# A change to a kernel

A Trainium2 kernel in raw Bass. Each change is traced through the code before it is run; then its result is given, and at the end why.

## The inputs

From the reference program:

~~~python
kernel_name = 'mk_xattn_ffn_d1_seqx_r4_6728f7'
~~~

The reference program's inputs, by name, type and shape:

~~~text
x: float32 [4, 1024, 256]
ctx_1024: float32 [4, 64, 256]
L0_xattn_Wq: float32 [256, 256]
L0_xattn_bq: float32 [256]
L0_xattn_Wk: float32 [256, 256]
L0_xattn_bk: float32 [256]
L0_xattn_Wv: float32 [256, 256]
L0_xattn_bv: float32 [256]
L0_ffn_gate_w: float32 [256, 8]
L0_ffn_w1: float32 [8, 256, 1024]
L0_ffn_w2: float32 [8, 1024, 256]
~~~

## The kernel

This version passes the check below. Parts that the changes do not touch are left out, as marked.

~~~python
from contextlib import ExitStack
import concourse.bass as bass
from concourse import mybir
F32 = mybir.dt.float32
F32R = mybir.dt.float32r
F16 = mybir.dt.float16
I32 = mybir.dt.int32
I16 = mybir.dt.int16
ALU = mybir.AluOpType
ACT = mybir.ActivationFunctionType
AX = mybir.AxisListType
P = 128
EPS = 1e-5
def wait_count(eng, sem, n):
    if isinstance(n, int) and n <= 0:
        return
    eng.wait_ge(sem, n)
def build(nc, x, xT, ctxT_in, Wq, WkT, Wv, WvT, bv, small, w1, w2, out):
    B, T, C = x.shape
    S = ctxT_in.shape[1] // B
    E, _, H = w1.shape
    CAP = 2 * T // E
    TC = T // P
    NC = B * TC
    KC = C // P
    HC = H // P
    GT = 4
    NG = NC // GT
    GB = TC // GT
# ... lines 30 to 37 left out
    assert NB == NU * NL and SL == 32
    BITS, RB = 15, 3
    KT = 2 ** RB - 1
    ROUNDS = BITS // RB
    HB = B // 2
    EX = E + 1
# ... lines 44 to 49 stand in the diff
    xn_dram = nc.dram_tensor("xn_rows", (B * T, CX), F32, kind="Internal").ap()
    x_v = x.rearrange("b (p c) d -> b p c d", c=TC)
    out_v = out.rearrange("b (p c) d -> p b c d", c=TC)
    xn_v = xn_dram.rearrange("(b p c) d -> p b c d", b=B, c=TC)
    out_rows = out.rearrange("b t d -> (b t) d")
    with ExitStack() as stack:
        def sb(name, shape, dt):
            return stack.enter_context(nc.sbuf_tensor(name, shape, dt))
        def sem(name):
            return stack.enter_context(nc.semaphore(name))
        bank = [stack.enter_context(nc.psum_tensor(f"bank{i}", [P, 512], F32)) for i in range(4)]
        wide = stack.enter_context(nc.psum_tensor("wide", [P, 4, 512], F32))
        bank += [wide[:, i] for i in range(4)]
        identf = sb("identf", [P, P], F32)
        onesb = sb("onesb", [P, P], F16)
        before = sb("before", [P, P], F16)
        ones_row = sb("ones_row", [1, P], F32)
# ... lines 67 to 71 left out
        neghalf = sb("neghalf", [P, NC], F32)
# ... lines 73 to 81 left out
        bv_ext = sb("bv_ext", [1, VX], F32)
        ctxT = sb("ctxT", [P, KC, B * S], F32)
        wkT = sb("wkT", [P, KC, C], F32)
        wvT = sb("wvT", [P, KC, VX], F32)
        kT = sb("kT", [P, KC, B * S], F32)
        qk = sb("qk", [P, KC, B, SX], F32)
        qk_bias = sb("qk_bias", [P, B, S], F32)
        v_sb = sb("v_sb", [S, B, VX], F32)
        v_odd = sb("v_odd", [P, B // 2, VX], F32)
        x_all = sb("x_all", [P, B, TC, CX], F32)
        st1 = sb("st1", [P, GT, 6], F32)
        mv1 = sb("mv1", [P, GT, 2], F32)
        ve1 = sb("ve1", [P, NC], F32)
        raw = sb("raw", [P, 4, KC, GP], F32)
        w1raw = raw[:, 0:2].rearrange("p a k n -> p (a k n)").rearrange("p (k h) -> p k h", k=KC)
        w2raw = raw[:, 2:4].rearrange("p a k n -> p (a k n)").rearrange("p (j d) -> p j d", j=HC)
        assert KC * H == 2 * KC * GP and HC * C == 2 * KC * GP
        rs1 = sb("rs1", [P, NC], F32)
        ysb = [sb(f"ysb{g}", [P, NL, C], F32) for g in range(NU)]
        assert NL == GT
        sq = ysb[0]
# ... lines 103 to 109 stand in the diff
        ve2 = sb("ve2", [P, NC], F32)
        rs2 = sb("rs2", [P, NC], F32)
        nb2 = sb("nb2", [P, NC], F32)
        gmax = sb("gmax", [P, NC], F32)
        gsum = sb("gsum", [P, NC], F32)
        prob = sb("prob", [P, B, TC, E], F32)
# ... lines 116 to 151 left out
        x_loaded = [sem(f"x_loaded{g}") for g in range(NG)]
        xT_loaded = [sem(f"xT_loaded{g}") for g in range(NG)]
        wq_summed = sem("wq_summed")
        wq_ready = sem("wq_ready")
        consts = sem("consts")
        bits_set = sem("bits_set")
        folded = sem("folded")
        kT0_ready = sem("kT0_ready")
        kT1_ready = sem("kT1_ready")
        gate_ready = sem("gate_ready")
        qk_ready = sem("qk_ready")
# ... lines 163 to 169 stand in the diff
        scored = sem("scored")
        score_ready = sem("score_ready")
        max_ready = sem("max_ready")
        exp_done = sem("exp_done")
        prb_turned = sem("prb_turned")
        prbT_ready = sem("prbT_ready")
        attended = sem("attended")
        rinv_ready = sem("rinv_ready")
# ... lines 178 to 184 stand in the diff
        rows_stored = sem("rows_stored")
        rows_added = sem("rows_added")
# ... lines 187 to 192 stand in the diff
        key_ready = sem("key_ready")
        found_ready = [sem(f"found_ready{h}") for h in range(2)]
        cand_ready = [sem(f"cand_ready{h}") for h in range(2)]
        over_ready = [[sem(f"over_ready{h}_{b}") for b in range(HB)] for h in range(2)]
# ... lines 197 to 211 left out
        raw_loaded = sem("raw_loaded")
# ... lines 213 to 226 left out
        bank_done = sem("bank_done")
        y_ready = sem("y_ready")
        dve_passed = sem("dve_passed")
        pe_passed = sem("pe_passed")
# ... lines 231 to 245 stand in the diff
            return bank[h][:, 0:HB * (KT + 1) * E].rearrange("p (b n) -> p b n", b=HB)
        def bases(i, n):
            return bank[2 + 2 * i][:, 0:n * 2 * B].rearrange("p (e m b) -> p e m b", e=n, m=2)
        def half(ap, h):
            return ap[:, h * HB:(h + 1) * HB]
        def columns_of(ap, g):
            return ap[:, bass.ts(g, GT)]
        def xcols(g):
            return x_all[:].rearrange("p b c d -> p (b c) d")[:, bass.ts(g, GT), 0:C]
        def extra_cols(g):
            return x_all[:].rearrange("p b c d -> p (b c) d")[:, bass.ts(g, GT), C:CX]
        def run_experts(eng, body):
            with eng.Fori(0, E - 1) as e:
                body(e, False)
            body(E - 1, True)
        block = stack.enter_context(nc.Block())
        @block.sync
        def _(sp):
            x_g = x.rearrange("b (p q c) d -> p b q c d", q=GB, c=GT)
            xT_g = xT.rearrange("(k p) b n -> p k b n", p=P)
            sp.dma_start(wkT[:], WkT.rearrange("(k p) d -> p k d", p=P)).then_inc(kv_loaded, 16)
            sp.dma_start(wq_sb[:], Wq.rearrange("(k p) d -> p k d", p=P)).then_inc(q_loaded, 16)
            def load_turned(g):
                sp.dma_start(raw[:, g % 4], xT_g[:, :, g // GB, g % GB * GP:(g % GB + 1) * GP]).then_inc(xT_loaded[g], 16)
            for g in range(NG):
                if g < 4:
# ... lines 272 to 293 stand in the diff
            def load_next(e, last):
                if not last:
                    sp.wait_ge(w2_split, HC * (e + 1))
                    sp.dma_start(w1raw[:], w1_v[:, e + 1]).then_inc(raw_loaded, 16)
                    sp.dma_start(w2raw[:], w2_v[:, e + 1]).then_inc(raw_loaded, 16)
            w1_v = w1.rearrange("e (k p) h -> p e k h", p=P)
            w2_v = w2.rearrange("e (k p) d -> p e k d", p=P)
            run_experts(sp, load_next)
        @block.gpsimd
        def _(pool):
            pool.memset(identf[:], 0.0).then_inc(bits_set, 1)
# ... lines 305 to 311 stand in the diff
            pool.memset(go_on[:], 1.0).then_inc(bits_set, 1)
            pool.wait_ge(bits_set, 3)
            pool.affine_select(out=identf[:], in_=identf[:], compare_op=ALU.not_equal, fill=1.0, base=0,
                               pattern=[[-1, P]], channel_multiplier=1).then_inc(consts, 1)
            pool.affine_select(out=before[:], in_=before[:], compare_op=ALU.is_gt, fill=0.0, base=0,
                               pattern=[[1, P]], channel_multiplier=-1).then_inc(consts, 1)
            pool.memset(onesb[:], 1.0).then_inc(consts, 1)
            pool.memset(floor_[:], 0).then_inc(consts, 1)
            pool.memset(go_on[:, :, :, :, 0:1], 0.0).then_inc(consts, 1)
            pool.iota(step_wide[:], [[0, ROUNDS], [1, KT + 1], [0, E]], base=0, channel_multiplier=0).then_inc(consts, 1)
            pool.iota(slot_no[:], [[1, SL], [0, TC]], base=0, channel_multiplier=0).then_inc(consts, 1)
            pool.iota(block_no[:], [[1, NB], [0, TC]], base=0, channel_multiplier=0).then_inc(consts, 1)
# ... lines 324 to 341 stand in the diff
                    at = bass.IndirectOffsetOnAxis(ap=gidx[:, g * NL + i:g * NL + i + 1], axis=0)
                    pool.indirect_dma_start(out=xg[g][:, i, :], out_offset=None, in_=xn_dram,
                                            in_offset=at).then_inc(gathered[g], 16)
            def scatter(g, e):
                for i in range(NL):
                    pool.wait_ge(y_ready, NL * (NU * e + g) + i + 1)
                    keep_wait(pool, pool_passed)
                    at = bass.IndirectOffsetOnAxis(ap=sidx[:, g * NL + i:g * NL + i + 1], axis=0)
                    pool.indirect_dma_start(out=out_rows, out_offset=at, in_=ysb[g][:, i, :], in_offset=None,
                                            compute_op=ALU.add).then_inc(rows_added, 16)
# ... lines 352 to 368 left out
            pool.wait_ge(rows_stored, 16 * NG)
# ... lines 370 to 372 left out
        def _(act):
            act.dma_start(ctxT[:], ctxT_in.rearrange("(k p) s -> p k s", p=P)).then_inc(kv_loaded, 16)
            act.dma_start(small_sb[:], small).then_inc(small_loaded, 16)
            act.dma_start(wvT[:, :, 0:C], WvT.rearrange("(k p) d -> p k d", p=P)).then_inc(v_loaded, 16)
            act.dma_start(wv_sb[:], Wv.rearrange("(k p) d -> p k d", p=P)).then_inc(v_loaded, 16)
            act.dma_start(bv_ext[:, 0:C], bv.rearrange("(a d) -> a d", a=1)).then_inc(v_loaded, 16)
            def keys():
                act.wait_ge(small_loaded, 16)
                act.wait_ge(folded, 1)
                act.activation(kT[:, 0], bank[3][:, 0:256], ACT.Identity, bias=bk_sb[:, 0:1]).then_inc(kT0_ready, 1)
            def folded_keys():
                act.wait_ge(folded, 4)
                act.activation(qk[:, :, :, 0:S], wide[:, 0].rearrange("p (k b s) -> p k b s", k=KC, b=B),
# ... lines 386 to 427 stand in the diff
                m, rs = columns_of(nb2, g), columns_of(rs2, g)
                for i in range(GT):
                    a = act.activation(xcols(g)[:, i, :], xcols(g)[:, i, :], ACT.Identity, bias=m[:, i:i + 1],
                                       scale=rs[:, i:i + 1])
# ... lines 432 to 438 stand in the diff
                normalise(g)
            act.activation(warm[:], neghalf[:, 0:1], ACT.Gelu)
            def w1_part(j, n):
                act.activation(w1hi[:, j], w1raw[:, :, bass.ts(j, P)], ACT.Copy).then_inc(w1_hi, 1)
            def w2_part(j, n):
                act.activation(w2hi[:, j], w2raw[:, j], ACT.Copy).then_inc(w2_hi, 1)
            act.wait_ge(raw_loaded, 32)
# ... lines 446 to 449 left out
            def x_part(g, k, n, src=2):
                act.wait_ge(xg_turned, n)
                act.activation(xhi[g][:, k], bank[src][:], ACT.Copy).then_inc(x_hi, 1)
            def gelu(s, n):
# ... lines 454 to 456 left out
                act.activation(hraw[s % 2][:], bank[s % 2][:], ACT.Gelu).then_inc(gelu_done, 1)
            def y_rows(g, e):
# ... lines 459 to 461 left out
                for i in range(NL):
                    if i % 2 == 0:
                        act.wait_ge(bank_done, (NL // 2) * (NU * e + g) + i // 2 + 1)
                    act.activation(ysb[g][:, i, :], bank[4 + 2 * g + i // 2][:, (i % 2) * C:(i % 2 + 1) * C],
                                       ACT.Copy, scale=pcol[g][:, i:i + 1]).then_inc(y_ready, 1)
# ... lines 467 to 470 left out
            def expert(e, last):
                for s in range(ST):
# ... lines 473 to 479 left out
                    if s == HC - 1 and not last:
                        act.wait_ge(raw_loaded, 32 * (e + 2))
# ... lines 482 to 495 left out
        def _(pe):
            def turn(dst, src, ident=identf):
                return pe.transpose(dst, src, ident[:])
            pe.wait_ge(kv_loaded, 32)
            for m in range(KC):
# ... lines 501 to 503 left out
                t.then_inc(folded, 1)
            pe.wait_ge(consts, N_CONST)
            pe.wait_ge(small_loaded, 16)
            for k in range(KC):
                t = pe.matmul(wide[:, 2, 0:E], inv_c[:], gate_sb[:, k, :], start=(k == 0), stop=(k == KC - 1))
            t.then_inc(folded, 1)
            def folded_keys():
                pe.wait_ge(kT0_ready, 1)
                pe.wait_ge(kT1_ready, 1)
                pe.wait_ge(wq_ready, KC)
                for m in range(KC):
                    for k in range(KC):
                        t = pe.matmul(wide[:, 0, m * 256:(m + 1) * 256], wq_sb[:, k, m * P:(m + 1) * P], kT[:, k, :],
                                      start=(k == 0), stop=(k == KC - 1))
                t.then_inc(folded, 1)
                for k in range(KC):
# ... lines 520 to 525 stand in the diff
                    for k in range(KC):
                        pe.matmul(wide[:, 2, 16 + r * EX:16 + (r + 1) * EX], wv_sb[:, k, r * P:(r + 1) * P],
                                  qk[:, k, 0, S:SX], start=(k == 0), stop=(k == KC - 1))
                for k in range(KC):
# ... lines 530 to 586 stand in the diff
                        pe.wait_ge(over_ready[h][b], r + 1)
                        for c in range(TC):
                            t = pe.matmul(counts(h)[:, b, E:], onesb[:], over[:, h * HB + b, c, :],
                                          start=(c == 0), stop=(c == TC - 1))
                    t.then_inc(counted[h], 1)
            def rank_bases(i, lo, hi):
                pe.wait_ge(summed, i + 1)
                sums = upto[:, lo:hi, :, :, TC - 1]
                o = bases(i, hi - lo)
# ... lines 596 to 672 left out
        def _(dve):
            dve.wait_ge(q_loaded, 16)
            dve.tensor_reduce(wq_mean[:], wq_sb[:], AX.X, ALU.add).then_inc(wq_summed, 1)
            dve.wait_ge(wq_summed, 1)
            dve.tensor_scalar(wq_mean[:], wq_mean[:], 1.0 / C, None, ALU.mult).then_inc(wq_summed, 1)
            dve.wait_ge(wq_summed, 2)
            for k in range(KC):
                dve.tensor_scalar(wq_sb[:, k], wq_sb[:, k], wq_mean[:, k:k + 1], None, ALU.subtract).then_inc(wq_ready, 1)
            dve.wait_ge(small_loaded, 16)
            dve.wait_ge(folded, 2)
            dve.tensor_scalar(kT[:, 1], wide[:, 3, 0:256], bk_sb[:, 1:2], None, ALU.add).then_inc(kT1_ready, 1)
            dve.wait_ge(folded, 3)
            for k in range(KC):
                dve.tensor_tensor(qk[:, k, :, S:S + E], gate_sb[:, k].unsqueeze(1).to_broadcast([P, B, E]),
                                  wide[:, 2, 0:E].unsqueeze(1).to_broadcast([P, B, E]),
                                  ALU.subtract).then_inc(gate_ready, 1)
            dve.wait_ge(consts, N_CONST)
            for r in range(ROUNDS):
                dve.tensor_scalar(step_wide[:, r], step_wide[:, r], BITS - RB * (r + 1), None,
# ... lines 692 to 762 stand in the diff
                full = [P, HB, KT + 1, E]
                dve.tensor_tensor(half(cand, h), half(floor_, h).unsqueeze(2).to_broadcast(full),
                                  step_bits[:, bass.ds(r, 1)].to_broadcast(full), ALU.bitwise_or).then_inc(cand_ready[h], 1)
            def compare(h, b, n):
                dve.wait_ge(cand_ready[h], n + 1)
                dve.tensor_tensor(
                    half(over, h)[:, b].rearrange("p c (k e) -> p c k e", k=KT),
                    half(key, h)[:, b].unsqueeze(2).to_broadcast([P, TC, KT, E]),
                    half(cand, h)[:, b, 1:].unsqueeze(1).to_broadcast([P, TC, KT, E]), ALU.is_ge).then_inc(over_ready[h][b], 1)
            def keep_reached(h, n):
                dve.wait_ge(counted[h], n + 1)
                dve.scalar_tensor_tensor(out=half(reached, h).rearrange("p b k e -> p b (k e)"), in0=counts(h),
                                         scalar=float(CAP), in1=half(cand, h).rearrange("p b k e -> p b (k e)"),
                                         op0=ALU.is_ge, op1=ALU.mult).then_inc(reached_ready[h], 1)
# ... lines 777 to 788 left out
            def bisect(n0):
# ... lines 790 to 796 left out
                assert (ROUNDS - 1) % UR == 0
# ... lines 798 to 804 left out
                compare(1, HB - 1, last)
                raise_floor(0, last)
                dve.wait_ge(floor_ready[0], last + 1)
            def end_half_1(last):
# ... lines 809 to 815 stand in the diff
                              ALU.bitwise_and).then_inc(key_parts, 1)
            for h in range(2):
                dve.memset(counts(h)[:, :, 0:E], float(T))
            dve.wait_ge(bits_ready, ROUNDS + 1)
# ... lines 820 to 826 left out
            for b in range(B):
                t = dve.tensor_tensor(above_found[:, b], upper[:, b], floor_[:, b].unsqueeze(1).to_broadcast([P, TC, E]),
# ... lines 829 to 835 left out
            dve.scalar_tensor_tensor(out=flat(above_found[:]), in0=flat(above_found[:]), scalar=float(2 ** BITS),
                                     in1=flat(lower[:]), op0=ALU.mult, op1=ALU.add).then_inc(key_parts, 1)
# ... lines 838 to 843 left out
            def place_chosen(i, lo, hi):
# ... lines 845 to 851 left out
                def rows(ap):
                    return ap[:, lo:hi].rearrange("p e m b c -> p (e m b) c")
                dve.wait_ge(masks, 2 * (i + 1))
                dve.tensor_tensor_scan(flat(upto), go_on[:, 0:n].rearrange("p e m b c -> p (e m b c)"), flat(mask), 0.0,
                                       ALU.mult, ALU.add).then_inc(summed, 1)
                dve.wait_ge(summed, i + 1)
                dve.wait_ge(ranked, i + 1)
                dve.tensor_tensor(rows(place), rows(upto),
                                  bases(i, n).rearrange("p e m b -> p (e m b)").unsqueeze(2).to_broadcast([P, n * 2 * B, TC]),
                                  ALU.add).then_inc(placed, 1)
                dve.wait_ge(placed, 3 * i + 1)
                dve.tensor_tensor(flat(place), flat(place), flat(mask), ALU.mult).then_inc(placed, 1)
# ... lines 864 to 867 left out
                dve.scalar_tensor_tensor(out=slots(slot_any), in0=pl[:, :, 0], scalar=-1.0, in1=pl[:, :, 1],
                                         op0=ALU.add, op1=ALU.add).then_inc(placed, 1)
# ... lines 870 to 878 left out
            def token_numbers(e):
                dve.wait_ge(tok_found, e + 1)
                dve.tensor_tensor(tok_val[:], in_block[:], tok_no[:].unsqueeze(1).to_broadcast([P, B, NB, TC]),
                                  ALU.mult).then_inc(tok_ready, 1)
# ... lines 883 to 887 left out
            def index_list(e):
                dve.wait_ge(listed, e + 1)
                for b in range(B):
                    at = slice(b * SL, (b + 1) * SL)
                    dve.tensor_scalar(gidx[at, :], bank[3][at, b * NB:(b + 1) * NB], float(b * T), None,
                                      ALU.add).then_inc(gidx_ready, 1)
            def x_rest_part(g, k, n, src=2):
                dve.wait_ge(x_hi, n)
                dve.tensor_tensor(xlo[g][:, k], bank[src][:], xhi[g][:, k].bitcast(F32), ALU.subtract).then_inc(x_split, 1)
            def prob_column(g, e):
                dve.tensor_copy(pcol[g][:].unsqueeze(2), xg[g][:, :, C:C + E][:, :, bass.ds(e, 1)]).then_inc(pcol_ready, 1)
            def split_h(s, n):
# ... lines 900 to 902 left out
                dve.tensor_tensor(hlo[s % 4][:], hraw[s % 2][:], hhi[s % 4][:].bitcast(F32),
                                  ALU.subtract).then_inc(h_split, 1)
            def w1_rest(j, n):
                dve.wait_ge(w1_hi, n + 1)
                dve.tensor_tensor(w1lo[:, j], w1raw[:, :, bass.ts(j, P)], w1hi[:, j].bitcast(F32),
                                  ALU.subtract).then_inc(w1_split, 1)
# ... lines 909 to 975 left out
def layout(inputs):
# ... lines 977 to 981 left out
    B, T, C = x.shape
    KC, TC = C // P, T // P
# ... lines 984 to 1013 left out
~~~

## The check

Each version is built for the chip and then run in the instruction-level simulator with its race detector on. The run must end, and the outputs must be finite and agree with the reference within bounds. A version can fail by a data race, a semaphore race, a deadlock, NaN or inf, wrong values, a read of memory that it has not written, or a refusal by the build. The simulator fills memory that was never written with NaN and refuses most reads of bytes that still belong to an earlier tile.

## Change 1, to the kernel above

~~~diff
--- before.py
+++ after.py
@@ -44,6 +44,8 @@
     SX = S + EX
     CX = C + EX
     VX = CX + 1
+    CS = int(C ** 0.5)
+    assert CS * CS == C and CS & (CS - 1) == 0
     GP = GT * P
     assert UB == HB and NU == 2
     assert KC == 2 and UT == 512 and B * S == 2 * P and NC * E == 256
@@ -103,7 +105,7 @@
         score = [sb(f"score{i}", [P, GT, S], F32) for i in range(2)]
         nmax = [sb(f"nmax{i}", [P, GT], F32) for i in range(2)]
         prb = [sb(f"prb{i}", [P, GT, S], F32) for i in range(2)]
-        prbT = sb("prbT", [S, GT * P], F32)
+        prbT = [sb(f"prbT{i}", [S, GT * P], F32) for i in range(2)]
         rinv = sb("rinv", [P, GT], F32)
         logits = sb("logits", [P, NC, E], F32)
         ss2 = sb("ss2", [P, NC], F32)
@@ -163,7 +165,7 @@
         qk_bias_ready = sem("qk_bias_ready")
         wvT_ready = sem("wvT_ready")
         v_ready = sem("v_ready")
-        v_moved = sem("v_moved")
+        v_moved = [sem(f"v_moved{q}") for q in range(B // 2)]
         stats1 = sem("stats1")
         var1 = sem("var1")
         rstd1 = sem("rstd1")
@@ -178,7 +180,7 @@
         extra_ready = sem("extra_ready")
         x1_ready = sem("x1_ready")
         squared = sem("squared")
-        ve2_ready = sem("ve2_ready")
+        var2 = sem("var2")
         rstd2 = sem("rstd2")
         nb2_ready = sem("nb2_ready")
         xn2_ready = sem("xn2_ready")
@@ -187,6 +189,7 @@
         settled = sem("settled")
         xn_stored = sem("xn_stored")
         soft = sem("soft")
+        normed = sem("normed")
         gexp = sem("gexp")
         bits_ready = sem("bits_ready")
         key_parts = sem("key_parts")
@@ -231,15 +234,16 @@
         pool_passed = sem("pool_passed")
         def keep_wait(eng, passed):
             eng.sem_inc(passed, 1)
-        LAST = 4
         N_CONST = 15
-        def active(j, stage):
-            return 0 <= j - stage < NG
-        def run_steps(eng, body, after={}):
-            for j in range(NG + LAST):
-                body(j)
-                if j in after:
-                    after[j]()
+        REST = 2
+        def rows_of(g):
+            return x_all[:].rearrange("p b c d -> p (b c) d")[:, bass.ts(g, GT), :]
+        def mean_cols(lo, hi):
+            return x_all[:].rearrange("p b c d -> p (b c) d")[:, lo:hi, C + E:CX]
+        def gate_cols(lo, hi):
+            return x_all[:].rearrange("p b c d -> p (b c) d")[:, lo:hi, C:C + E]
+        def attended_bank(g, i):
+            return bank[i] if g == NG - 1 else wide[:, i]
         def score_bank(g):
             return bank[g % 2][:, 0:GT * SX].rearrange("p (i s) -> p i s", i=GT)
         def counts(h):
@@ -272,22 +276,24 @@
                     load_turned(g)
                 sp.dma_start(xcols(g), x_g[:, g // GB, g % GB]).then_inc(x_loaded[g], 16)
             out_g = out.rearrange("b (p q c) d -> p b q c d", q=GB, c=GT)
-            def step(j):
-                if active(j, 1) and j - 1 + 4 < NG:
-                    sp.wait_ge(scored, j)
-                    load_turned(j - 1 + 4)
-                if active(j, 4):
-                    g = j - 4
-                    sp.wait_ge(x1_ready, GT * (g + 1))
-                    sp.dma_start(out_g[:, g // GB, g % GB], xcols(g)).then_inc(rows_stored, 16)
-            def odd_values():
-                sp.wait_ge(v_ready, 2)
-                sp.dma_start(v_sb[:, 1:B:2, :], v_odd[S:P]).then_inc(v_moved, 16)
-            def first_weights():
-                sp.wait_ge(scored, NG)
-                sp.dma_start(w1raw[:], w1[0].rearrange("(k p) h -> p k h", p=P)).then_inc(raw_loaded, 16)
-                sp.dma_start(w2raw[:], w2[0].rearrange("(k p) d -> p k d", p=P)).then_inc(raw_loaded, 16)
-            run_steps(sp, step, {2: odd_values, NG + 1: first_weights})
+            def move_odd(q):
+                sp.wait_ge(v_ready, 2 * (q + 1))
+                sp.dma_start(v_sb[:, 2 * q + 1:2 * q + 2, :], v_odd[S:P, q:q + 1]).then_inc(v_moved[q], 16)
+            def store_rows(g):
+                sp.wait_ge(x1_ready, GT * (g + 1))
+                sp.dma_start(out_g[:, g // GB, g % GB], xcols(g)).then_inc(rows_stored, 16)
+            for g in range(4, NG):
+                sp.wait_ge(scored, g - 3)
+                load_turned(g)
+                if g == 5:
+                    move_odd(0)
+            move_odd(1)
+            for g in range(NG):
+                if g == NG - 3:
+                    sp.wait_ge(scored, NG)
+                    sp.dma_start(w1raw[:], w1[0].rearrange("(k p) h -> p k h", p=P)).then_inc(raw_loaded, 16)
+                    sp.dma_start(w2raw[:], w2[0].rearrange("(k p) d -> p k d", p=P)).then_inc(raw_loaded, 16)
+                store_rows(g)
             for b in range(B):
                 sp.wait_ge(xn2_ready, GB * (b + 1) + 1)
                 sp.dma_start(xn_v[:, b], x_all[:, b]).then_inc(xn_stored, 16)
@@ -305,7 +311,7 @@
             pool.memset(before[:], 1.0).then_inc(bits_set, 1)
             pool.memset(ones_row[:], 1.0).then_inc(consts, 1)
             pool.memset(inv_c[:], 1.0 / C).then_inc(consts, 1)
-            pool.memset(qk[:, :, :, SX - 1:SX], 1.0 / C).then_inc(consts, 1)
+            pool.memset(qk[:, :, :, SX - 1:SX], 1.0 / (C * CS)).then_inc(consts, 1)
             pool.memset(neghalf[:], -0.5).then_inc(consts, 1)
             pool.memset(wvT[:, :, CX:VX], 0.0).then_inc(consts, 1)
             pool.memset(bv_ext[:, CX:VX], 1.0).then_inc(consts, 1)
@@ -324,18 +330,25 @@
             pool.iota(tok_no[:], [[0, NB], [1, TC]], base=0, channel_multiplier=TC,
                       allow_small_or_imprecise_dtypes=True).then_inc(consts, 1)
             pool.wait_ge(consts, N_CONST)
-            def step(j):
-                if active(j, 0):
-                    g = j
-                    pool.wait_ge(var1, g + 1)
-                    pool.tensor_tensor(columns_of(rs1, g), columns_of(ve1, g), neghalf[:, 0:GT],
-                                       ALU.pow).then_inc(rstd1, 1)
+            for g in range(NG):
+                pool.wait_ge(stats1, 2 * g + 2)
+                pool.tensor_scalar(columns_of(ve1, g), mv1[:, :, 1], EPS, None, ALU.add).then_inc(var1, 1)
+                pool.wait_ge(var1, g + 1)
+                pool.tensor_tensor(columns_of(rs1, g), columns_of(ve1, g), neghalf[:, 0:GT], ALU.pow).then_inc(rstd1, 1)
             def factors(lo, hi, n):
-                pool.wait_ge(ve2_ready, n)
+                pool.wait_ge(var2, n)
                 pool.tensor_tensor(rs2[:, lo:hi], ve2[:, lo:hi], neghalf[:, lo:hi], ALU.pow).then_inc(rstd2, 1)
-            run_steps(pool, step, {NG + 1: lambda: factors(0, NC - 3 * GT, 1),
-                                   NG + 2: lambda: factors(NC - 3 * GT, NC - GT, 2)})
-            factors(NC - GT, NC, 3)
+            n = 0
+            for lo, hi in ((0, NC - 3 * GT), (NC - 3 * GT, NC - 2 * GT), (NC - 2 * GT, NC - GT)):
+                n += 1
+                pool.wait_ge(squared, hi)
+                pool.tensor_scalar(ve2[:, lo:hi], ss2[:, lo:hi], EPS, None, ALU.add).then_inc(var2, 1)
+                factors(lo, hi, n)
+            pool.wait_ge(squared, NC - REST)
+            pool.tensor_scalar(ve2[:, NC - GT:NC - REST], ss2[:, NC - GT:NC - REST], EPS, None, ALU.add).then_inc(var2, 1)
+            pool.wait_ge(stats1, 2 * NG + 2)
+            pool.tensor_scalar(ve2[:, NC - REST:NC], mv1[:, GT - REST:GT, 1], EPS, None, ALU.add).then_inc(var2, 1)
+            factors(NC - GT, NC, n + 2)
             def gather(g):
                 keep_wait(pool, pool_passed)
                 for i in range(NL):
@@ -386,42 +399,57 @@
                                ACT.Copy).then_inc(qk_ready, 1)
                 act.wait_ge(folded, 5)
                 act.activation(qk_bias[:].rearrange("p b s -> p (b s)"), wide[:, 1, 0:B * S], ACT.Copy).then_inc(qk_bias_ready, 1)
+            def folded_values():
                 act.wait_ge(folded, 6)
                 act.activation(wvT[:, :, C:CX], wide[:, 2, 16:16 + KC * EX].rearrange("p (k s) -> p k s", k=KC),
                                ACT.Copy).then_inc(wvT_ready, 1)
                 act.activation(bv_ext[:, C:CX], wide[0:1, 2, 64:64 + EX], ACT.Copy).then_inc(wvT_ready, 1)
-            def values():
-                act.wait_ge(folded, 7)
-                for b in range(2):
-                    dst = v_sb[:, 0:B:2, :] if b == 0 else v_odd[S:P]
-                    act.activation(dst, wide[b * S:(b + 1) * S, 0:B // 2, 0:VX], ACT.Copy).then_inc(v_ready, 1)
-            def step(j):
-                if active(j, 3):
-                    g = j - 3
-                    act.wait_ge(prb_turned, g + 1)
-                    act.activation(prbT[:], bank[3][0:S, :], ACT.Copy).then_inc(prbT_ready, 1)
-                if active(j, 4):
-                    g = j - 4
-                    wait_count(act, squared, GT * g)
-                    m, ss = extra_cols(g)[:, :, E:EX], columns_of(ss2, g)
-                    for i in range(GT):
-                        act.wait_ge(x1_ready, GT * g + i + 1)
-                        act.activation(sq[:, i, :], xcols(g)[:, i, :], ACT.Square, bias=m[:, i, :], scale=-1.0,
-                                       accum_out=ss[:, i:i + 1]).then_inc(squared, 1)
-                if active(j, 2):
-                    g = j - 2
-                    act.wait_ge(score_ready, g + 1)
-                    act.activation(extra_cols(g), score_bank(g)[:, :, S:SX], ACT.Copy).then_inc(extra_ready, 1)
-                    act.wait_ge(max_ready, g + 1)
-                    wait_count(act, prb_turned, g - 1)
-                    for i in range(GT):
-                        a = act.activation(prb[g % 2][:, i, :], score[g % 2][:, i, :], ACT.Exp, bias=nmax[g % 2][:, i:i + 1])
-                    a.then_inc(exp_done, 1)
+            def values(q):
+                src = (wide[:, 0], bank[2])[q]
+                act.wait_ge(folded, 7 + q)
+                act.activation(v_sb[:, 2 * q], src[0:S, 0:VX], ACT.Copy).then_inc(v_ready, 1)
+                act.activation(v_odd[S:P, q], src[S:P, 0:VX], ACT.Copy).then_inc(v_ready, 1)
+            def copy_turned(g):
+                act.wait_ge(prb_turned, g + 1)
+                wait_count(act, attended, g - 1)
+                act.activation(prbT[g % 2][:], bank[3][0:S, :], ACT.Copy).then_inc(prbT_ready, 1)
+            def exponentials(g):
+                act.wait_ge(score_ready, g + 1)
+                act.activation(extra_cols(g), score_bank(g)[:, :, S:SX], ACT.Copy).then_inc(extra_ready, 1)
+                act.wait_ge(max_ready, g + 1)
+                wait_count(act, prb_turned, g - 1)
+                for i in range(GT):
+                    a = act.activation(prb[g % 2][:, i, :], score[g % 2][:, i, :], ACT.Exp, bias=nmax[g % 2][:, i:i + 1])
+                a.then_inc(exp_done, 1)
+            def squares(g):
+                wait_count(act, squared, GT * g)
+                for i in range(GT - (REST if g == NG - 1 else 0)):
+                    act.wait_ge(x1_ready, GT * g + i + 1)
+                    act.activation(sq[:, i, :], xcols(g)[:, i, :], ACT.Square, bias=extra_cols(g)[:, i, E:EX],
+                                   scale=-1.0 / CS, accum_out=columns_of(ss2, g)[:, i:i + 1]).then_inc(squared, 1)
             keys()
-            run_steps(act, step, {0: folded_keys, 1: values})
-            act.wait_ge(soft, 3)
-            pr = prob[:].rearrange("p b c e -> p (b c e)")
-            act.activation(pr, pr, ACT.Exp).then_inc(gexp, 1)
+            folded_keys()
+            folded_values()
+            exponentials(0)
+            copy_turned(0)
+            exponentials(1)
+            values(0)
+            for g in range(NG - 2):
+                if g > 0:
+                    squares(g - 1)
+                copy_turned(g + 1)
+                exponentials(g + 2)
+                if g == 1:
+                    values(1)
+            copy_turned(NG - 1)
+            for g in range(NG - 3, NG):
+                squares(g)
+            def gate_exp(lo, hi, n):
+                act.wait_ge(soft, 3 * (n + 1))
+                pr = prob[:].rearrange("p b c e -> p (b c) e")[:, lo:hi]
+                act.activation(pr, pr, ACT.Exp).then_inc(gexp, 1)
+            gate_exp(0, NC - 3 * GT, 0)
+            gate_exp(NC - 3 * GT, NC, 1)
             act.wait_ge(rows_stored, 16 * NG)
             act.wait_ge(nb2_ready, 1)
             def normalise(g):
@@ -432,7 +460,7 @@
                 a.then_inc(xn2_ready, 1)
             for g in range(GB):
                 normalise(g)
-            act.wait_ge(soft, 6)
+            act.wait_ge(normed, 6)
             act.activation(x_all[:, :, :, C:C + E].rearrange("p b c e -> p (b c) e"),
                            prob[:].rearrange("p b c e -> p (b c) e"), ACT.Copy).then_inc(xn2_ready, 1)
             with act.Fori(GB, NG) as g:
@@ -520,6 +548,7 @@
                     t = pe.matmul(wide[:, 1, 0:B * S], bq_sb[:, k:k + 1].to_broadcast([P, P]), kT[:, k, :],
                                   start=(k == 0), stop=(k == KC - 1))
                 t.then_inc(folded, 1)
+            def folded_values():
                 pe.wait_ge(gate_ready, KC)
                 pe.wait_ge(v_loaded, 48)
                 for r in range(KC):
@@ -530,57 +559,67 @@
                     t = pe.matmul(wide[0:1, 2, 64:64 + EX], bv_col[:, k:k + 1], qk[:, k, 0, S:SX],
                                   start=(k == 0), stop=(k == KC - 1))
                 t.then_inc(folded, 1)
-            def values():
-                pe.wait_ge(wvT_ready, 2)
-                pe.wait_ge(qk_ready, 1)
-                pe.wait_ge(qk_bias_ready, 1)
-                for q in range(B // 2):
-                    for k in range(KC):
-                        pe.matmul(wide[:, q, 0:VX], ctxT[:, k, q * P:(q + 1) * P], wvT[:, k, :], start=(k == 0), stop=False)
-                    t = pe.matmul(wide[:, q, 0:VX], ones_row[:], bv_ext[:], start=False, stop=True)
-                t.then_inc(folded, 1)
+            def values(q):
+                dst = (wide[:, 0], bank[2])[q]
+                for k in range(KC):
+                    pe.matmul(dst[:, 0:VX], ctxT[:, k, q * P:(q + 1) * P], wvT[:, k, :], start=(k == 0), stop=False)
+                pe.matmul(dst[:, 0:VX], ones_row[:], bv_ext[:], start=False, stop=True).then_inc(folded, 1)
             def keep_warm(dst, n):
                 for _ in range(n):
                     turn(dst[:, 0:P], identf[:])
-            def odd_values():
-                pe.wait_ge(v_moved, 16)
-            def step(j):
-                if active(j, 3):
-                    g = j - 3
-                    if g == NG - 1:
-                        keep_warm(bank[0], 8)
-                    pe.wait_ge(exp_done, g + 1)
-                    wait_count(pe, prbT_ready, g)
-                    keep_wait(pe, pe_passed)
-                    for i in range(GT):
-                        t = turn(bank[3][0:S, i * P:(i + 1) * P], prb[g % 2][:, i, :])
-                    t.then_inc(prb_turned, 1)
-                    if g == NG - 1:
-                        keep_warm(bank[0], 6)
-                if active(j, 1):
-                    g = j - 1
-                    pe.wait_ge(xT_loaded[g], 16)
-                    if g == 0:
-                        pe.wait_ge(qk_ready, 1)
-                    wait_count(pe, score_ready, g - 1)
-                    wait_count(pe, extra_ready, g - 1)
-                    for i in range(GT):
-                        for k in range(KC):
-                            t = pe.matmul(score_bank(g)[:, i], raw[:, g % 4, k, i * P:(i + 1) * P], qk[:, k, g // GB, :],
-                                          start=(k == 0), stop=(k == KC - 1))
-                    t.then_inc(scored, 1)
-                if 1 < j < NG:
-                    keep_warm(bank[2], 6)
-                if active(j, 3):
-                    g = j - 3
-                    if g == 0:
-                        pe.wait_ge(v_ready, 2)
-                    pe.wait_ge(prbT_ready, g + 1)
+            def scores(g):
+                pe.wait_ge(xT_loaded[g], 16)
+                wait_count(pe, score_ready, g - 1)
+                wait_count(pe, extra_ready, g - 1)
+                for i in range(GT):
+                    for k in range(KC):
+                        t = pe.matmul(score_bank(g)[:, i], raw[:, g % 4, k, i * P:(i + 1) * P], qk[:, k, g // GB, :],
+                                      start=(k == 0), stop=(k == KC - 1))
+                t.then_inc(scored, 1)
+            def turn_prb(g):
+                pe.wait_ge(exp_done, g + 1)
+                wait_count(pe, prbT_ready, g)
+                keep_wait(pe, pe_passed)
+                for i in range(GT):
+                    t = turn(bank[3][0:S, i * P:(i + 1) * P], prb[g % 2][:, i, :])
+                t.then_inc(prb_turned, 1)
+            def attend(g):
+                pe.wait_ge(prbT_ready, g + 1)
+                if g == NG - 1:
+                    pe.wait_ge(score_ready, NG)
+                    pe.wait_ge(extra_ready, NG)
+                else:
                     wait_count(pe, x1_ready, GT * g)
-                    for i in range(GT):
-                        t = pe.matmul(wide[:, i, 0:VX], prbT[:, i * P:(i + 1) * P], v_sb[:, g // GB, :], start=True, stop=True)
-                    t.then_inc(attended, 1)
-            run_steps(pe, step, {0: folded_keys, 1: values, 4: odd_values})
+                for i in range(GT):
+                    t = pe.matmul(attended_bank(g, i)[:, 0:VX], prbT[g % 2][:, i * P:(i + 1) * P], v_sb[:, g // GB, :],
+                                  start=True, stop=True)
+                    if g == NG - 1 and i == GT - REST - 1:
+                        t.then_inc(attended, 1)
+                t.then_inc(attended, 1)
+            folded_keys()
+            pe.wait_ge(qk_ready, 1)
+            scores(0)
+            folded_values()
+            scores(1)
+            turn_prb(0)
+            pe.wait_ge(wvT_ready, 2)
+            values(0)
+            for g in range(NG):
+                if g + 2 < NG:
+                    scores(g + 2)
+                if g + 1 < NG:
+                    turn_prb(g + 1)
+                if g == 1:
+                    values(1)
+                elif g < NG - 1:
+                    if g == 2:
+                        pe.wait_ge(v_ready, 4)
+                    keep_warm(bank[2], 3)
+                if g == 0:
+                    pe.wait_ge(v_ready, 2)
+                if g % (2 * GB) == GB:
+                    pe.wait_ge(v_moved[g // (2 * GB)], 16)
+                attend(g)
             with pe.Fori(0, 2 * ROUNDS) as r:
                 for h in range(2):
                     for b in range(HB):
@@ -692,71 +731,120 @@
                                   ALU.logical_shift_left).then_inc(bits_ready, 1)
             dve.wait_ge(bits_ready, ROUNDS)
             dve.tensor_copy(step_bits[:], step_wide[:]).then_inc(bits_ready, 1)
-            def step(j):
-                if active(j, 4):
-                    g = j - 4
-                    rows = x_all[:].rearrange("p b c d -> p (b c) d")[:, bass.ts(g, GT), :]
-                    dve.wait_ge(attended, g + 1)
-                    dve.reciprocal(rinv[:].unsqueeze(2), wide[:, :, CX:VX]).then_inc(rinv_ready, 1)
-                    dve.wait_ge(extra_ready, g + 1)
-                    dve.wait_ge(rinv_ready, g + 1)
-                    for i in range(GT):
-                        dve.scalar_tensor_tensor(out=rows[:, i, :], in0=wide[:, i, 0:CX], scalar=rinv[:, i:i + 1],
-                                                 in1=rows[:, i, :], op0=ALU.mult, op1=ALU.add).then_inc(x1_ready, 1)
-                if active(j, 2):
-                    g = j - 2
-                    dve.wait_ge(rstd1, g + 1)
-                    dve.wait_ge(scored, g + 1)
-                    wait_count(dve, exp_done, g - 1)
-                    if g == 0:
-                        dve.wait_ge(qk_bias_ready, 1)
-                    for i in range(GT):
-                        t = dve.scalar_tensor_tensor(out=score[g % 2][:, i, :], in0=score_bank(g)[:, i, 0:S],
-                                                     scalar=columns_of(rs1, g)[:, i:i + 1], in1=qk_bias[:, g // GB, :],
-                                                     op0=ALU.mult, op1=ALU.add)
-                    t.then_inc(score_ready, 1)
-                if active(j, 0):
-                    g = j
-                    dve.wait_ge(x_loaded[g], 16)
-                    keep_wait(dve, dve_passed)
-                    for i in range(GT):
-                        t = dve.bn_stats(st1[:, i, :], xcols(g)[:, i, :])
-                    t.then_inc(stats1, 1)
-                if active(j, 2):
-                    g = j - 2
-                    dve.wait_ge(score_ready, g + 1)
-                    dve.tensor_reduce(nmax[g % 2][:], score[g % 2][:], AX.X, ALU.max, negate=True).then_inc(max_ready, 1)
-                if active(j, 0):
-                    g = j
-                    dve.wait_ge(stats1, 2 * g + 1)
-                    keep_wait(dve, dve_passed)
-                    for i in range(GT):
-                        t = dve.bn_aggr(mv1[:, i, :], st1[:, i, :])
-                    t.then_inc(stats1, 1)
-                    dve.wait_ge(stats1, 2 * g + 2)
-                    dve.tensor_scalar(columns_of(ve1, g), mv1[:, :, 1], EPS, None, ALU.add).then_inc(var1, 1)
-            def variances(lo, hi):
-                dve.wait_ge(squared, hi)
-                dve.tensor_scalar(ve2[:, lo:hi], ss2[:, lo:hi], 1.0 / C, EPS, ALU.mult, ALU.add).then_inc(ve2_ready, 1)
-            run_steps(dve, step, {NG + 1: lambda: variances(0, NC - 3 * GT),
-                                  NG + 2: lambda: variances(NC - 3 * GT, NC - GT)})
-            variances(NC - GT, NC)
-            pr = prob[:].rearrange("p b c e -> p (b c) e")
-            dve.wait_ge(rstd2, 3)
-            dve.tensor_tensor(logits[:], x_all[:, :, :, C:C + E].rearrange("p b c e -> p (b c) e"),
-                              rs2[:].unsqueeze(2).to_broadcast([P, NC, E]), ALU.mult).then_inc(soft, 1)
-            dve.wait_ge(soft, 1)
-            dve.tensor_reduce(gmax[:], logits[:], AX.X, ALU.max).then_inc(soft, 1)
-            dve.wait_ge(soft, 2)
-            dve.tensor_tensor(pr, logits[:], gmax[:].unsqueeze(2).to_broadcast([P, NC, E]), ALU.subtract).then_inc(soft, 1)
-            dve.scalar_tensor_tensor(out=nb2[:].unsqueeze(2), in0=x_all[:].rearrange("p b c d -> p (b c) d")[:, :, C + E:CX],
-                                     scalar=-1.0, in1=rs2[:].unsqueeze(2), op0=ALU.mult, op1=ALU.mult).then_inc(nb2_ready, 1)
-            dve.wait_ge(gexp, 1)
-            dve.tensor_reduce(gsum[:], pr, AX.X, ALU.add).then_inc(soft, 1)
-            dve.wait_ge(soft, 4)
-            dve.reciprocal(gmax[:], gsum[:]).then_inc(soft, 1)
-            dve.wait_ge(soft, 5)
-            dve.tensor_tensor(pr, pr, gmax[:].unsqueeze(2).to_broadcast([P, NC, E]), ALU.mult).then_inc(soft, 1)
+            def tile_stats(g):
+                dve.wait_ge(x_loaded[g], 16)
+                wait_count(dve, stats1, 2 * g)
+                keep_wait(dve, dve_passed)
+                for i in range(GT):
+                    t = dve.bn_stats(st1[:, i, :], xcols(g)[:, i, :])
+                t.then_inc(stats1, 1)
+            def variance(g):
+                dve.wait_ge(stats1, 2 * g + 1)
+                wait_count(dve, var1, g)
+                keep_wait(dve, dve_passed)
+                for i in range(GT):
+                    t = dve.bn_aggr(mv1[:, i, :], st1[:, i, :])
+                t.then_inc(stats1, 1)
+            def scale_scores(g):
+                dve.wait_ge(rstd1, g + 1)
+                dve.wait_ge(scored, g + 1)
+                wait_count(dve, exp_done, g - 1)
+                if g == 0:
+                    dve.wait_ge(qk_bias_ready, 1)
+                for i in range(GT):
+                    t = dve.scalar_tensor_tensor(out=score[g % 2][:, i, :], in0=score_bank(g)[:, i, 0:S],
+                                                 scalar=columns_of(rs1, g)[:, i:i + 1], in1=qk_bias[:, g // GB, :],
+                                                 op0=ALU.mult, op1=ALU.add)
+                t.then_inc(score_ready, 1)
+            def row_max(g):
+                dve.wait_ge(score_ready, g + 1)
+                dve.tensor_reduce(nmax[g % 2][:], score[g % 2][:], AX.X, ALU.max, negate=True).then_inc(max_ready, 1)
+            def invert_sums(g):
+                dve.wait_ge(attended, g + 1)
+                wait_count(dve, x1_ready, GT * g)
+                dve.reciprocal(rinv[:].unsqueeze(2), wide[:, :, CX:VX]).then_inc(rinv_ready, 1)
+            def residual(g, i):
+                dve.scalar_tensor_tensor(out=rows_of(g)[:, i, :], in0=attended_bank(g, i)[:, 0:CX], scalar=rinv[:, i:i + 1],
+                                         in1=rows_of(g)[:, i, :], op0=ALU.mult, op1=ALU.add).then_inc(x1_ready, 1)
+            def add_attended(g):
+                dve.wait_ge(extra_ready, g + 1)
+                dve.wait_ge(rinv_ready, g + 1)
+                for i in range(GT):
+                    residual(g, i)
+            def add_last():
+                g, n = NG - 1, GT - REST
+                dve.wait_ge(extra_ready, NG)
+                dve.wait_ge(x1_ready, GT * g)
+                for h in range(2):
+                    dve.wait_ge(attended, NG + h)
+                    for i in range(h * n, (h + 1) * n):
+                        dve.reciprocal(rinv[:, i:i + 1], bank[i][:, CX:VX]).then_inc(rinv_ready, 1)
+                    for i in range(h * n, (h + 1) * n):
+                        dve.wait_ge(rinv_ready, g + i + 1)
+                        residual(g, i)
+            def last_stats():
+                dve.wait_ge(x1_ready, NC)
+                dve.wait_ge(var1, NG)
+                dve.wait_ge(stats1, 2 * NG)
+                keep_wait(dve, dve_passed)
+                for i in range(GT - REST, GT):
+                    t = dve.bn_stats(st1[:, i, :], xcols(NG - 1)[:, i, :])
+                t.then_inc(stats1, 1)
+                dve.wait_ge(stats1, 2 * NG + 1)
+                for i in range(GT - REST, GT):
+                    t = dve.bn_aggr(mv1[:, i, :], st1[:, i, :])
+                t.then_inc(stats1, 1)
+            def below_max(lo, hi, n):
+                pr = prob[:].rearrange("p b c e -> p (b c) e")[:, lo:hi]
+                dve.tensor_tensor(logits[:, lo:hi], gate_cols(lo, hi), rs2[:, lo:hi].unsqueeze(2).to_broadcast([P, hi - lo, E]),
+                                  ALU.mult).then_inc(soft, 1)
+                dve.wait_ge(soft, 3 * n + 1)
+                dve.tensor_reduce(gmax[:, lo:hi], logits[:, lo:hi], AX.X, ALU.max).then_inc(soft, 1)
+                dve.wait_ge(soft, 3 * n + 2)
+                dve.tensor_tensor(pr, logits[:, lo:hi], gmax[:, lo:hi].unsqueeze(2).to_broadcast([P, hi - lo, E]),
+                                  ALU.subtract).then_inc(soft, 1)
+            def over_sum(lo, hi, n):
+                pr = prob[:].rearrange("p b c e -> p (b c) e")[:, lo:hi]
+                dve.wait_ge(gexp, n + 1)
+                dve.tensor_reduce(gsum[:, lo:hi], pr, AX.X, ALU.add).then_inc(normed, 1)
+                dve.wait_ge(normed, 3 * n + 1)
+                dve.reciprocal(gmax[:, lo:hi], gsum[:, lo:hi]).then_inc(normed, 1)
+                dve.wait_ge(normed, 3 * n + 2)
+                dve.tensor_tensor(pr, pr, gmax[:, lo:hi].unsqueeze(2).to_broadcast([P, hi - lo, E]),
+                                  ALU.mult).then_inc(normed, 1)
+            tile_stats(0)
+            variance(0)
+            tile_stats(1)
+            scale_scores(0)
+            row_max(0)
+            variance(1)
+            tile_stats(2)
+            scale_scores(1)
+            row_max(1)
+            variance(2)
+            tile_stats(3)
+            variance(3)
+            for g in range(NG - 1):
+                if g + 2 < NG:
+                    scale_scores(g + 2)
+                    row_max(g + 2)
+                if g + 4 < NG:
+                    tile_stats(g + 4)
+                invert_sums(g)
+                if g + 4 < NG:
+                    variance(g + 4)
+                if g == NG - 2:
+                    dve.wait_ge(rstd2, 1)
+                    below_max(0, NC - 3 * GT, 0)
+                add_attended(g)
+            add_last()
+            last_stats()
+            over_sum(0, NC - 3 * GT, 0)
+            dve.wait_ge(rstd2, 4)
+            below_max(NC - 3 * GT, NC, 1)
+            dve.scalar_tensor_tensor(out=nb2[:].unsqueeze(2), in0=mean_cols(0, NC), scalar=-float(CS), in1=rs2[:].unsqueeze(2),
+                                     op0=ALU.mult, op1=ALU.mult).then_inc(nb2_ready, 1)
+            over_sum(NC - 3 * GT, NC, 1)
             def flat(ap):
                 return ap.rearrange("p b c e -> p (b c e)")
             def try_bits(h, r, n):
@@ -809,7 +897,7 @@
                 keep_reached(1, last)
                 raise_floor(1, last)
                 dve.wait_ge(floor_ready[1], last + 1)
-            dve.wait_ge(soft, 6)
+            dve.wait_ge(normed, 6)
             dve.tensor_scalar(flat(upper[:]), flat(prob[:].bitcast(I32)), BITS, None,
                               ALU.logical_shift_right).then_inc(key_parts, 1)
             dve.tensor_scalar(flat(lower[:]), flat(prob[:].bitcast(I32)), 2 ** BITS - 1, None,
~~~

### Trace

1. The diff in order.
- New `CS`.
- `prbT` doubled, `v_moved` split per pair, `ve2_ready` becomes `var2`, new `normed`. `run_steps` goes; helpers `rows_of`, `mean_cols`, `gate_cols`, `attended_bank` arrive.
- SP: new order of `load_turned`, `move_odd`, weight loads and row stores.
- Pool: the `qk` constant column becomes `1/(C*CS)`; Pool takes over `ve1` and `ve2`.
- ACT: `folded_values` split off, `values(q)`, two `prbT` buffers, squares scaled by `-1/CS`, `gate_exp` in two parts, the wait on `normed`.
- PE: `folded_values` split off, `values(q)` into `wide[:, 0]` and `bank[2]`, last attend into `bank[0..3]`, new call order.
- DVE: unrolled order, `add_last`, `last_stats`, softmax in two ranges, wait on `normed`.

2. Sizes. `KC == 2` gives C = 256, so CS = 16. `B * S == 256` with `v_odd[S:P]` gives S = 64, B = 4. For a concrete trip E = 8 is assumed, which gives NC = 32, TC = 8, NG = 8, GB = 2, EX = 9, SX = 73, VX = 266. The extra `prbT` costs 4*128*4 = 2048 bytes per partition; the total cannot be formed from the printed lines.

3. Is the scaling consistent? The mean column holds mean/16. Square of `-x/16 + mean/16`, summed over 256 elements, is the variance, so `ss2 + EPS` is right. `nb2` multiplies by `-float(CS)`, which gives -mean*rs2. The Wv and bv extensions use the same qk column, so both addends carry 1/16. The algebra closes.

4. Do the statistics counts agree? DVE increments `stats1` to 1, 2 for g=0, to 9, 10 for g=4, and to 16 for g=7. `variance(g)` waits `var1 >= g`, so Pool has read `mv1` of the previous group. Pool waits `2g+2`. `last_stats` takes 17 and 18; Pool's final wait is 2*8+2 = 18. `var2` reaches 5 and `rstd2` reaches 4, matching `dve.wait_ge(rstd2, 4)`. The counts match.

5. Does the last attend match its consumer? `attended` is 7 after g=6, 8 after i=1 and 9 after i=3. `add_last` waits 8 and 9. `rinv_ready` is 7 beforehand and `g + i + 1` gives 8..11. Banks 0 and 1 are released by `score_ready` and `extra_ready` of 8, bank 3 by `prbT_ready` 8, and bank 2 by `v_ready` 4 awaited at g=2; later writes there are PE's own `keep_warm`. No conflict here.

6. Odd values: batch 1 is g=2,3, batch 3 is g=6,7. `g % 4 == 2` waits `v_moved[0]` at g=2 and `v_moved[1]` at g=6. SP moves pair 0 after `scored` 2, before g=6. `values(1)` comes at g=1 and SP's `move_odd(1)` needs `scored` 4, given by `scores(3)` also at g=1. No cycle appears.

7. PE formerly waited `qk_bias_ready` before `wide` was reused. Can `attend(0)` write `wide[:, 1]` while ACT reads it for `qk_bias`? `turn_prb(0)` waits `exp_done`, which follows `max_ready`, `score_ready` and DVE's `dve.wait_ge(qk_bias_ready, 1)`. The chain covers it.

8. PE's new start is `folded_keys()`, `pe.wait_ge(qk_ready, 1)`, `scores(0)`, `folded_values()`. What does `scores(0)` read? Its moving operand is `qk[:, k, g // GB, :]`, so `qk[:, k, 0, 0:73]`. Columns 0..63 come from ACT (`qk_ready`), column 72 from Pool (`consts`, awaited by PE). Columns 64..71 come from DVE: `dve.tensor_tensor(qk[:, k, :, S:S + E], ...).then_inc(gate_ready, 1)`.

9. Where does PE wait for `gate_ready`? The line `pe.wait_ge(gate_ready, KC)` used to be inside `folded_keys`, before all scores. The hunk places `def folded_values():` ahead of it, and that function is called after `scores(0)`. So the wait now follows the first read of the gate columns.

10. Does another chain cover it? PE's waits up to `scores(0)`: `kv_loaded`, `consts`, `small_loaded`, `kT0_ready`, `kT1_ready`, `wq_ready`, `qk_ready`, `xT_loaded[0]`. `kT1_ready` comes from the DVE instruction in front of the gate writes, and `wq_ready` from still earlier ones. The gate writes follow `dve.wait_ge(folded, 3)`. `qk_ready` comes from ACT, which waits only `folded` 4; PE raises that itself without awaiting DVE's gate writes. ACT's keys wait `small_loaded` and `folded` 1. SP's load of group 0 depends on nothing from DVE. In `scores(0)` the counts `g - 1` are -1, so `wait_count` returns. Nothing orders DVE's two writes before PE's read.

11. Is the overlap real? The bytes are the same: partitions 0..127, k = 0 and 1, batch 0, columns 64..71. The Trainium skill's big picture page says engines run in parallel, synchronise only through semaphores, and that unsynchronised access to the same memory is a hazard. The long KC*KC matmuls and the ACT copy make DVE likely to finish first, so the values would probably come out right, yet likely timing is no order. `scores(1)` follows `folded_values` and is covered.

12. Remaining places: `gate_exp` waits `soft` 3 and 6, the final `normed` is 6, and `copy_turned(g)` waits `attended >= g-1` before reusing a `prbT` slot; all agree. `last_stats` drops `keep_wait` before `bn_aggr`, but its `stats1` wait is printed and precedes the reads.

13. Forecast: the first unordered pair met is DVE's gate column write against PE's read in `scores(0)`. It is missing on every schedule of the code, ahead of any later stage. The race detector should report it.

Verdict before the run: it fails with a data race (chance of passing: 6 in 100).

### Result

The version failed with a data race.

~~~text
RaceCondition: Single-core race (core 0)
READ(qk) without proper synchronization with prior op WRITE(qk) which is DVE instruction #6, but this READ is only synchronized with DVE instructions through #5.
Prior Instruction I-2095 : DVE TensorTensor wait:S[folded]>=3 out=[dt.float32@qk_set+64:[[584, 128], [73, 4], [1, 8]]] in=[dt.float32@small_sb_set+6:[[22, 128], [0, 4], [1, 8]], dt.float32@wide_set+1024:[[2048, 128], [0, 4], [1, 8]]] op=AluOpType.subtract  update:S[gate_ready]++1
Current Instruction I-955 :  PE Matmult wait:S[xT_loaded0]>=16 out=[dt.float32@bank0_set:[[512, 128], [1, 73]]] in=[dt.float32@qk_set:[[584, 128], [1, 73]], dt.float32@raw_set:[[4096, 128], [1, 128]]] start_tensor_calc=True stop_tensor_calc=False tile_size=(128, 128) tile_position=(0, 0) 
~~~

## Trying a fix

Steps 8 to 10 found this. DVE's write at `qk_set+64`, raising `gate_ready`, is DVE instruction #6; PE's matmul behind `xT_loaded0`, reading 73 columns, is covered only through #5. Moving the `gate_ready` wait before `scores(0)` supplies the order and still covers `folded_values`.

~~~diff
--- before.py
+++ after.py
@@ -550,5 +550,4 @@
                 t.then_inc(folded, 1)
             def folded_values():
-                pe.wait_ge(gate_ready, KC)
                 pe.wait_ge(v_loaded, 48)
                 for r in range(KC):
@@ -599,4 +598,5 @@
             folded_keys()
             pe.wait_ge(qk_ready, 1)
+            pe.wait_ge(gate_ready, KC)
             scores(0)
             folded_values()
~~~

Both DVE writes now precede every read of the gate columns. DVE needs only `folded` 3 for them, which PE raises inside its earlier work, so the moved wait closes no cycle; no count or space changes. The printed orders of `wide`, `prbT`, `v_sb` and the statistics hold when recounted. The remaining risk is a second fault hidden by this one, for instance at `last_stats`, where `bn_aggr` has no `keep_wait`. Chance of passing: 84 in 100.

The patched version passed the check.

The run confirms that moving the `gate_ready` wait orders both gate writes before `scores(0)`, and the check finds no second fault behind this one; the patched version was not run on a chip. It cures the fault and keeps the new call order, giving up only an overlap of `scores(0)` with the gate writes. "DVE needs only `folded` 3" is false: printed waits on `q_loaded`, `wq_summed` and `small_loaded` come first. None needs later PE work.

## Why change 1 failed

The rule is in the Trainium skill's big picture page: engines synchronise only through semaphores, and unsynchronised access to the same memory is a real hazard. Before the change, the `gate_ready` wait stood inside PE's `folded_keys()`, ahead of all scores, so it protected `scores(0)` as well. A chip could read gate columns that DVE has not yet written.

The trace in hindsight. The forecast was right, by the real cause. Steps 8 to 10 decided it, and they hold: the wait follows the first read, and `kT1_ready` stops one DVE instruction short. The assumed E = 8 of step 2 is confirmed by the message's `[1, 8]` and 73 columns. Step 11's view that DVE would probably finish first is a guess about timing, not run. The other places closed in steps 3 to 7 and 12 are consistent with the patched version, which passed and differs from the failing one only in the place of that wait; that settles them for the simulator only.

To carry over. When a consumer or a wait is moved, list every range that the consumer reads and check that each writer is ordered before it; a wait on the writing engine's preceding instruction does not cover the next one.
